# A change to a kernel

A Trainium2 kernel in raw Bass. Each change is traced through the code before it is run; then its result is given, and at the end why.

## The inputs

The reference program's inputs, by name, type and shape:

~~~text
L0_attn_hidden_states: float32 [1, 2048, 512]
L0_attn_q_w: float32 [512, 512]
L0_attn_q_b: float32 [512]
L0_attn_k_w: float32 [512, 512]
L0_attn_k_b: float32 [512]
L0_attn_v_w: float32 [512, 512]
L0_attn_v_b: float32 [512]
L0_attn_o_w: float32 [512, 512]
L0_attn_o_b: float32 [512]
L0_ffn_sw1: float32 [256, 512]
L0_ffn_swg: float32 [256, 512]
L0_ffn_sw2: float32 [512, 256]
L0_ffn_rw1: float32 [16, 256, 128]
L0_ffn_rwg: float32 [16, 256, 128]
L0_ffn_rw2: float32 [16, 128, 256]
L0_ffn_Wg: float32 [16, 512]
L0_ffn_Wdown: float32 [128, 512]
L0_ffn_Wup: float32 [512, 128]
L0_ffn_biases: float32 [16]
L1_attn_w_qkv: float32 [512, 1536]
L1_attn_w_out: float32 [512, 512]
L1_attn_q_gamma: float32 [32]
L1_attn_k_gamma: float32 [32]
L1_ffn_w_router: float32 [512]
L1_ffn_wq: float32 [512, 2048]
L1_ffn_bq: float32 [2048]
L1_ffn_wk: float32 [512, 1024]
L1_ffn_bk: float32 [1024]
L1_ffn_wv: float32 [512, 1024]
L1_ffn_bv: float32 [1024]
L1_ffn_wo: float32 [2048, 512]
L1_ffn_w_gate: float32 [512, 2048]
L1_ffn_w_up: float32 [512, 2048]
L1_ffn_w_down: float32 [2048, 512]
L1_ffn_ln1_w: float32 [512]
L1_ffn_ln2_w: float32 [512]
~~~

## The kernel

This version passes the check below. Parts that the changes do not touch are left out, as marked.

~~~python
from contextlib import ExitStack
import numpy as np
import concourse.bass as bass
from concourse import mybir
P = 128
F32 = mybir.dt.float32
F32R = mybir.dt.float32r
BF16 = mybir.dt.bfloat16
U32 = mybir.dt.uint32
I32 = mybir.dt.int32
ALU = mybir.AluOpType
ACT = mybir.ActivationFunctionType
AX = mybir.AxisListType.X
T = 2048
D = 512
NT = T // P
NC = D // P
TB = 512
NB = T // TB
BT = TB // P
# ... lines 21 to 25 left out
EXPERTS, TOPK, LAT, HID = 16, 8, 128, 256
ROUTE_SCALE = 2.5
WINDOW = 1024
SEL = T // 8
NS = SEL // P
NHQ, NHK, HDF = 16, 8, 128
INTER = 2048
def raw(ap):
    return ap.bitcast(F32)
class Chain:
    def __init__(self, eng, sem):
        self.eng, self.sem, self.n = eng, sem, 0
    def done(self, ins):
        self.n += 1
        ins.then_inc(self.sem, 1)
        self.eng.wait_ge(self.sem, self.n)
def mm3(pe, out, parts, start=True, stop=True, **kw):
    last = None
    for n, ((ah, al), (bh, bl)) in enumerate(parts):
        end = n == len(parts) - 1
        pe.matmul(out, ah, bh, start=start and n == 0, stop=False, **kw)
        pe.matmul(out, ah, bl, start=False, stop=False, **kw)
        last = pe.matmul(out, al, bh, start=False, stop=stop and end, **kw)
    return last
def mm32(pe, out, parts, start=True, stop=True, **kw):
    last = None
    for n, (a, b) in enumerate(parts):
        last = pe.matmul(out, a, b, start=start and n == 0, stop=stop and n == len(parts) - 1, **kw)
# ... lines 54 to 57 left out
    def sb(self, name, shape, dt=F32):
        return self.stack.enter_context(self.nc.sbuf_tensor(self.tag + name, shape, dt))
# ... lines 60 to 63 left out
def stage_constants(nc, G, first_loads):
    zeroed, made, blocks = G.sem("const_zeroed"), G.sem("const_made"), G.sem("const_blocks")
    with nc.Block() as block:
        @block.sync
        def _(sp):
            first_loads(sp)
        @block.gpsimd
        def _(pool):
            pool.memset(G.ident[:, :], 0.0)
            pool.memset(G.upper[:, :], 0.0)
            pool.memset(G.strict[:, :], 1.0)
            pool.memset(G.lower[:, :], 0.0).then_inc(zeroed, 1)
            pool.wait_ge(zeroed, 1)
            pool.affine_select(out=G.ident[:, :], in_=G.ident[:, :], compare_op=ALU.not_equal, fill=1.0,
                               base=0, pattern=[[-1, P]], channel_multiplier=1).then_inc(made, 1)
            pool.affine_select(out=G.upper[:, :], in_=G.upper[:, :], compare_op=ALU.is_ge, fill=NEG,
                               base=0, pattern=[[1, P]], channel_multiplier=-1).then_inc(made, 1)
            pool.affine_select(out=G.lower[:, :], in_=G.lower[:, :], compare_op=ALU.is_ge, fill=NEG,
                               base=0, pattern=[[-1, P]], channel_multiplier=1).then_inc(made, 1)
            pool.affine_select(out=G.strict[:, :], in_=G.strict[:, :], compare_op=ALU.is_gt, fill=0.0,
                               base=0, pattern=[[1, P]], channel_multiplier=-1).then_inc(made, 1)
        @block.vector
        def _(dve):
            dve.memset(G.headmask[:, :], 0.0).then_inc(blocks, 1)
            dve.memset(G.ones[:, :], 1.0)
            dve.memset(G.ksb[:, :, :], 0.0)
            dve.wait_ge(blocks, 1)
            for j in range(P // HD):
                dve.memset(G.headmask[j * HD:(j + 1) * HD, j * HD:(j + 1) * HD], 1.0)
            dve.wait_ge(made, 4)
            dve.tensor_copy(G.identb[:, :], G.ident[:, :])
            dve.tensor_copy(G.identr[:, :], G.ident[:, :]).then_inc(blocks, 1)
            dve.wait_ge(blocks, 2)
class SplitWeights:
    def __init__(self, G, M, tag, jobs, cols=1024, ring=2, stage=None, first=0, held=0):
        self.ring, self.first, self.held = ring, first, held
        self.w_in = [G.sem(f"{tag}w_in{n}") for n in range(ring)]
        self.w_hi, self.w_lo = G.sem(tag + "w_hi"), G.sem(tag + "w_lo")
        self.pieces, self.upto = [], []
        for hi, lo, src in jobs:
# ... lines 104 to 110 left out
    def at(self, n):
        return self.stage[:, (n + self.first) % self.ring, 0:self.pieces[n][0].shape[1]]
    def load(self, queue, first=0, end=None):
        for n in range(first, len(self.pieces) if end is None else end):
            src = self.pieces[n][2]
            if n >= self.ring:
                queue.wait_ge(self.w_lo, n - self.ring + 1)
            queue.dma_start(self.at(n).rearrange("p (c n) -> p c n", c=src.shape[1]), src
                            ).then_inc(self.w_in[n % self.ring], 16)
    def high(self, act, first=0, end=None):
        for n in range(first, len(self.pieces) if end is None else end):
            hi = self.pieces[n][0]
            if n >= self.held:
                act.wait_ge(self.w_in[n % self.ring], 16 * ((n - self.held) // self.ring + 1))
            act.activation(hi, self.at(n), ACT.Copy).then_inc(self.w_hi, 1)
    def low(self, dve, first=0, end=None):
        for n in range(first, len(self.pieces) if end is None else end):
            hi, lo = self.pieces[n][:2]
            dve.wait_ge(self.w_hi, n + 1)
            dve.tensor_tensor(lo, self.at(n), raw(hi), ALU.subtract).then_inc(self.w_lo, 1)
    def ready(self, pe, job):
        pe.wait_ge(self.w_lo, self.upto[job])
TOKEN_GROUPS = ((0, 2), (2, 4), (4, 8), (8, 12), (12, 16))
def load_tokens(queue, G, I, n):
    a, z = TOKEN_GROUPS[n]
    queue.dma_start(G.X[:, a:z, :], I["x"].rearrange("(t p) d -> p t d", p=P)[:, a:z, :]).then_inc(G.x_in[n], 16)
def stage_keys(nc, G, I, S, weights):
    x_in = G.x_in
    assert TOKEN_GROUPS[-1][1] == NT
    gb_in = G.sem("kv_gb_in")
    group_at = {a: n for n, (a, _) in enumerate(TOKEN_GROUPS)}
# ... lines 142 to 176 stand in the diff
            return h[:, c * k:(c + 1) * k], l[:, c * k:(c + 1) * k]
        def x(t, c):
            cols = slice(t * P, (t + 1) * P)
            return xTh[:, c, cols], xTl[:, c, cols]
# ... lines 181 to 186 stand in the diff
        @block.sync
# ... lines 188 to 198 stand in the diff
            sp.wait_ge(G.wt_out, 16 * NB)
        @block.tensor
        def _(pe):
            def transposes(t):
                pe.wait_ge(xn_ready, t + 1)
                if t >= 2:
# ... lines 205 to 227 stand in the diff
                pe.wait_ge(lo_ready, (b + 1) * BT)
# ... lines 229 to 261 stand in the diff
                    for n in range(NT):
                        cols = slice((n % BT) * P, (n % BT + 1) * P)
                        last = pe.transpose(pss[SMALL][:, n * EXPERTS:(n + 1) * EXPERTS], eT(n // BT)[:, cols],
                                            G.ident[0:EXPERTS, 0:EXPERTS])
                    last.then_inc(ez_mm, 1)
                if TURNED <= t:
                    b = t - TURNED
                    if b < NB:
                        pe.wait_ge(gate_done, 1)
                        wait(pe, wt_sb, b)
# ... lines 272 to 278 stand in the diff
                cols = slice(*TOKEN_GROUPS[g])
                act.wait_ge(var_ready, g + 1)
                act.activation(sd[:, cols], ve[:, cols], ACT.Sqrt).then_inc(sd_ready, 1)
# ... lines 282 to 290 stand in the diff
                act.activation(xTh[:, :, t * P:(t + 1) * P], turned(t), ACT.Copy).then_inc(hi_ready, 1)
            def features(t):
                act.wait_ge(kx_ready, t + 1)
                if t >= 2:
                    act.wait_ge(kp_ready, t - 1)
                act.activation(ke[:, t % 2, :], kx[:, t % 2, :], ACT.Relu, scale=-1.0).then_inc(n_ready, 1)
# ... lines 297 to 302 stand in the diff
            high(0)
            weights.high(act, 1, 2)
            normal(1)
            high(1)
            weights.high(act, 2, 4)
# ... lines 308 to 310 left out
            root(2)
            for t in range(NT):
                if t in (1, 3):
                    root(3 + t // 2)
# ... lines 315 to 330 stand in the diff
                    act.activation(groot[:, :, :], gz[:, :, :], ACT.Sqrt).then_inc(root_ready, 1)
                if TURNED < t:
                    b = t - TURNED - 1
# ... lines 334 to 341 stand in the diff
            def statistics(g):
                cols = slice(*TOKEN_GROUPS[g])
                dve.wait_ge(x_in[g], 16)
                for t in range(*TOKEN_GROUPS[g]):
                    last = dve.bn_stats(stats[:, t, :], X[:, t, :])
                chain.done(last)
                for t in range(*TOKEN_GROUPS[g]):
                    last = dve.bn_aggr(mv[:, t, :], stats[:, t, :])
                chain.done(last)
                dve.tensor_scalar_add(ve[:, cols], mv[:, cols, 1], LN_EPS).then_inc(var_ready, 1)
            def scales(g):
                cols = slice(*TOKEN_GROUPS[g])
                dve.wait_ge(sd_ready, g + 1)
                chain.done(dve.reciprocal(rstd[:, cols], sd[:, cols]))
                dve.scalar_tensor_tensor(shift[:, cols], mv[:, cols, 0], -1.0, rstd[:, cols], ALU.mult, ALU.mult
                                         ).then_inc(rstd_ready, 1)
            def low(t):
# ... lines 359 to 364 stand in the diff
                chain.done(dve.tensor_scalar_add(gz[:, :, :], pss[SMALL][:, 0:NT * EXPERTS].rearrange(
                    "p (t e) -> p t e", t=NT), 1.0))
                chain.done(dve.reciprocal(gp[:, :, :], gz[:, :, :]))
                chain.done(dve.tensor_tensor(gbias[:, :, :], gp[:, :, :],
                                             gb[:, :].unsqueeze(1).to_broadcast([P, NT, EXPERTS]), ALU.add))
                for t in range(NT):
                    last = dve.max(top[:, t, :], gbias[:, t, :])
                chain.done(last)
                for t in range(NT):
                    last = dve.match_replace(grep[:, t, :], top[:, t, :], gbias[:, t, :], NEG)
                chain.done(last)
                chain.done(dve.tensor_tensor(grep[:, :, :], grep[:, :, :], gbias[:, :, :], ALU.not_equal))
                chain.done(dve.tensor_tensor(gw[:, :, :], gp[:, :, :], grep[:, :, :], ALU.mult))
                chain.done(dve.reduce_sum(gsum[:, :], gw[:, :, :], axis=AX))
                chain.done(dve.reciprocal(ginv[:, :], gsum[:, :]))
                chain.done(dve.tensor_scalar(ginv[:, :], ginv[:, :], ROUTE_SCALE, None, ALU.mult))
                dve.tensor_tensor(gz[:, :, :], gp[:, :, :], ginv[:, :].unsqueeze(2).to_broadcast([P, NT, EXPERTS]),
                                  ALU.mult).then_inc(share_ready, 1)
            def roots():
                dve.wait_ge(share_ready, 1)
                dve.wait_ge(root_ready, 1)
                chain.done(dve.tensor_scalar(groot[:, :, :], groot[:, :, :], 1e-30, None, ALU.max))
                chain.done(dve.reciprocal(gbias[:, :, :], groot[:, :, :]))
                chain.done(dve.tensor_tensor(gbias[:, :, :], gbias[:, :, :], gz[:, :, :], ALU.mult))
# ... lines 389 to 395 stand in the diff
            low(0)
            weights.low(dve, 1, 2)
            low(1)
            weights.low(dve, 2, 4)
            statistics(1)
# ... lines 401 to 425 stand in the diff
                    scales(3 + t // 2)
                if t == GATES:
# ... lines 428 to 433 stand in the diff
        eng.wait_ge(sem, value)
def looped(eng, iterations, body):
    body(0, True, False)
    with eng.Fori(1, iterations - 1) as i:
        body(i, False, False)
    body(iterations - 1, False, True)
def stage_experts(nc, G, I, S):
# ... lines 441 to 446 left out
    W = 2 * HID + 2 * LAT
    RING = 4
    LATE = 3
    with ExitStack() as stack:
        M = Memory(nc, stack, "ex_")
# ... lines 452 to 456 left out
        wh, wl = M.sb("wh", [P, 2, W], F32R), M.sb("wl", [P, 2, W], F32R)
# ... lines 458 to 460 left out
        block = stack.enter_context(nc.Block())
        acc = [G.ps[b] for b in range(NB)]
        G.acc = acc
# ... lines 464 to 486 left out
        def _(pe):
# ... lines 488 to 492 left out
            def w(par, col):
                return wh[:, par, col:col + P], wl[:, par, col:col + P]
            def xl(b):
                return xlh[:, b * TB:(b + 1) * TB], xll[:, b * TB:(b + 1) * TB]
            def gates(i, k):
# ... lines 498 to 506 left out
                mm3(pe, gate[k % 2][:, :], [(w(par, HID + half * P), xl(b))]).then_inc(g_mm, 1)
            def ups(i, k):
# ... lines 509 to 511 left out
                mm3(pe, up[k % 2][:, :], [(w(par, half * P), xl(b))]).then_inc(u_mm, 1)
            def downs(i, k, first, last):
# ... lines 514 to 517 left out
                mm3(pe, acc[b][:, :], [(w(par, 2 * HID + half * P), (hh[:, s, :], hl[:, s, :]))],
                    start=first and 0 <= k < U and half == 0, stop=last and k >= U and half == 1,
                    skip_group_check=True).then_inc(down_done, 1)
# ... lines 521 to 533 left out
        def _(act):
            def latent(b):
                act.wait_ge(xl_mm, b + 1)
                act.activation(xlh[:, b * TB:(b + 1) * TB], acc[b][:, :], ACT.Copy).then_inc(xl_hi, 1)
            def split(i, e):
# ... lines 539 to 541 left out
                act.activation(wh[:, e % 2, :], ws[:, e % 2, :], ACT.Copy).then_inc(w_hi, 1)
# ... lines 543 to 547 left out
            def high(i, k):
                n = i * 2 * U + k
                act.wait_ge(h_done, n + 1)
                wait(act, down_done, n - RING + 1)
                act.activation(hh[:, k % RING, :], h[:, k % RING, :], ACT.Copy).then_inc(hh_done, 1)
# ... lines 553 to 569 left out
        def _(pool):
            def split(i, e):
                n = i * 2 + e
                pool.wait_ge(w_hi, n + 1)
                pool.tensor_tensor(wl[:, e % 2, :], ws[:, e % 2, :], raw(wh[:, e % 2, :]), ALU.subtract).then_inc(w_lo, 1)
            def low(i, k):
                n = i * 2 * U + k
                pool.wait_ge(hh_done, n + 1)
                wait(pool, down_done, n - RING + 1)
                pool.tensor_tensor(hl[:, k % RING, :], h[:, k % RING, :], raw(hh[:, k % RING, :]), ALU.subtract
                                   ).then_inc(hl_done, 1)
# ... lines 581 to 588 left out
        def _(dve):
# ... lines 590 to 595 left out
            for b in range(NB):
                cols = slice(b * TB, (b + 1) * TB)
                dve.wait_ge(xl_hi, b + 1)
                dve.tensor_tensor(xll[:, cols], acc[b][:, :], raw(xlh[:, cols]), ALU.subtract).then_inc(xl_lo, 1)
# ... lines 600 to 608 left out
            def hidden(i, k):
# ... lines 610 to 612 left out
                wait(dve, hl_done, n - RING + 1)
                dve.tensor_tensor(h[:, k % RING, :], up[k % 2][:, :], tt[:, k % 2, :], ALU.mult).then_inc(h_done, 1)
# ... lines 615 to 624 left out
def stage_attend0(nc, G, I):
    q_mm, e_done, r_done, qp_done, z_mm, zi_done, zs_mm, at_done, link, b_in = (
        G.sem("at_" + n) for n in ("q_mm", "e", "r", "qp", "z_mm", "zi", "zs_mm", "at", "link", "b_in"))
    n_done, nqb_done, sums_made, pair_done, second_done = (G.sem("at_" + n) for n in ("n", "nqb", "sums", "pair", "second"))
    turned, kv_hi, kv_lo, m_mm, m_hi, m_lo = (G.sem("at_" + n) for n in ("turned", "kv_hi", "kv_lo", "m_mm", "m_hi", "m_lo"))
    G.u_mm = G.sem("o0_u_mm")
    acc_hi, acc_lo = G.sem("at_acc_hi"), G.sem("at_acc_lo")
    with ExitStack() as stack:
        M = Memory(nc, stack, "at_")
        qh, ql = G.wqh, G.wql
        oh, ol = M.sb("oh", [P, NC * D], F32R), M.sb("ol", [P, NC * D], F32R)
        weights = SplitWeights(G, M, "o0s_", [
# ... lines 637 to 649 left out
        block = stack.enter_context(nc.Block())
# ... lines 651 to 657 left out
        def _(sp):
            sp.dma_start(qb[:, :], I["q_b"]).then_inc(b_in, 16)
            weights.load(sp)
        @block.tensor
        def _(pe):
# ... lines 663 to 685 left out
            def shared_part(half, name):
# ... lines 687 to 692 left out
                wh, wl = G.sw[name]
# ... lines 694 to 849 left out
def stage_output0(nc, G, I, S):
# ... lines 851 to 858 left out
    var_ready, sd_ready, rstd_ready, xn_ready, xt_ready, hi_ready, lo_ready, res_ready, link = (
        G.sem("b_" + n) for n in ("var", "sd", "rstd", "xn", "xt", "hi", "lo", "res", "link"))
    wr_in, sc_done, r_stored, plus_ready = (G.sem("b_" + n) for n in ("wr_in", "sc", "r_stored", "plus"))
    RING = 4
    xn_stored = [G.sem(f"b_xn_stored{n}") for n in range(RING)]
    with ExitStack() as stack:
        M = Memory(nc, stack, "o0_")
        w = dict(G.sw, o=(G.wqh, G.wql))
        jobs = []
        for name, src, cols in (("sw2", "sw2T", 2 * D), ("up", "wupT", D)):
# ... lines 869 to 871 left out
        weights = SplitWeights(G, M, "o0w_", jobs, cols=D, ring=NC, stage=G.stage)
        QUERIES = weights.upto[1]
        PIECES = weights.upto[2]
# ... lines 875 to 880 left out
        rstd, shift, plus = M.sb("rstd", [P, 2]), M.sb("shift", [P, 2]), M.sb("plus", [P, 2])
        xn, wr, weighed = M.sb("xn", [P, RING, D]), M.sb("wr", [P, D]), M.sb("weighed", [P, D], BF16)
# ... lines 883 to 885 left out
        block = stack.enter_context(nc.Block())
# ... lines 887 to 947 left out
        def _(pool):
# ... lines 949 to 964 left out
            for c in range(POOLED):
                part = slice(c * D, (c + 1) * D)
                src = G.stage[:, (PIECES + c) % NC, :]
# ... lines 968 to 1032 left out
        def _(act):
# ... lines 1034 to 1069 left out
            def high(t):
                act.wait_ge(xt_ready, t + 1)
                act.activation(G.xTh[:, :, t * P:(t + 1) * P], G.ps[6 + t % 2].rearrange("p (c n) -> p c n", c=NC),
                               ACT.Copy).then_inc(hi_ready, 1)
# ... lines 1074 to 1102 left out
        def _(dve):
# ... lines 1104 to 1118 left out
            def total(t):
# ... lines 1120 to 1137 left out
            def low(t):
                dve.wait_ge(hi_ready, t + 1)
                cols = slice(t * P, (t + 1) * P)
                dve.tensor_tensor(G.xTl[:, :, cols], G.ps[6 + t % 2].rearrange("p (c n) -> p c n", c=NC),
                                  raw(G.xTh[:, :, cols]), ALU.subtract).then_inc(lo_ready, 1)
# ... lines 1143 to 1187 left out
def stage_qkv(nc, G, I, S):
    names = ("q_mm", "k_mm", "v_mm", "sq", "ms", "sd", "rs", "sum", "t2", "y", "yt_mm", "hh", "hl", "v_sb", "link", "ones")
    q_mm, k_mm, v_mm, sq_done, ms_done, sd_done, rs_done, sum_done, t2_done, y_done, yt_mm, hh_done, hl_done, v_sb, link, ones_done = (
# ... lines 1191 to 1194 left out
    G.qk_out, G.v_out = qk_out, v_out
    G.maxima_sems = [G.lasting_sem("l1_" + n) for n in ("a_mm", "a_red", "nm", "mh", "m", "mr_mm", "mr_sb")]
# ... lines 1197 to 1201 left out
    G.MADE = 2 * (NT - 1 - BEGIN) + 1
# ... lines 1203 to 1205 left out
    with ExitStack() as stack:
        M = Memory(nc, stack, "qkv_")
# ... lines 1208 to 1231 left out
        G.last_heads, G.last_values = store_heads, last_values
        G.clear_semaphores()
        block = stack.enter_context(nc.Block())
# ... lines 1235 to 1268 left out
        def _(pe):
            def x(t, c):
                cols = slice(t * P, (t + 1) * P)
                return G.xTh[:, c, cols], G.xTl[:, c, cols]
# ... lines 1273 to 1315 left out
            def values(t):
                wait(pe, v_sb, t if t >= 3 else t - 1)
                if t == 0:
                    for c in range(NC):
                        pe.wait_ge(vwl_done, c + 1)
                        last = mm3(pe, G.ps[4], [(x(0, c), (w["v"][0][:, c * D:(c + 1) * D], w["v"][1][:, c * D:(c + 1) * D]))],
                                   start=c == 0, stop=c == NC - 1)
                    last.then_inc(v_mm, 1)
                else:
                    product(t, "v", value_bank(t)).then_inc(v_mm, 1)
# ... lines 1326 to 1346 left out
        def _(act):
            def high(t):
                for k in range(2):
                    act.wait_ge(yt_mm, 2 * t + k + 1)
                    if t >= 2:
                        act.wait_ge(qk_out[t % 2], 64 * (t // 2))
                    act.activation(yh[:, t % 2, k, :, :], G.ps[6 + k].rearrange("p (g n) -> p g n", g=NC),
                                   ACT.Copy).then_inc(hh_done, 1)
# ... lines 1355 to 1409 left out
        def _(pool):
            pool.memset(vs[:, :, :, HD:2 * HD], 1.0).then_inc(ones_done, 1)
            for t in range(NT):
                pool.wait_ge(rs_done, t + 1)
                for k in range(2):
                    pool.wait_ge(sum_done, 2 * t + k + 1)
                    wait(pool, yt_mm, 2 * (t - 1) + k + 1)
                    pool.tensor_tensor(y[:, k, :].rearrange("p (h d) -> p h d", h=H0),
                                       t2[:, k, :].rearrange("p (h d) -> p h d", h=H0),
                                       rs[:, t % 2, k, :].unsqueeze(2).to_broadcast([P, H0, HD]), ALU.mult).then_inc(y_done, 1)
                if t == NT // 2:
                    pool.wait_ge(y_done, 2 * (t + 1))
                    pool.memset(raw(G.k0[3 * HD:3 * HD + 2, :, :]), 1.0).then_inc(ones_done, 1)
                    pool.wait_ge(ones_done, 2)
            pool.memset(vbuf[NT - 1][:, :, HD:2 * HD], 1.0).then_inc(ones_done, 1)
# ... lines 1425 to 1427 left out
            def low(t):
                for k in range(2):
                    dve.wait_ge(hh_done, 2 * t + k + 1)
                    dve.tensor_tensor(yl[:, t % 2, k, :, :], G.ps[6 + k].rearrange("p (g n) -> p g n", g=NC),
                                      raw(yh[:, t % 2, k, :, :]), ALU.subtract).then_inc(hl_done, 1)
# ... lines 1433 to 1539 left out
def sums_of(dram, b0, b1):
    n = (b1 - b0) * H0 * TB // P
    return dram[b0:b1].rearrange("b h t -> (b h t)").rearrange("(p n) -> p n", n=n)
# ... lines 1543 to 1546 left out
def stage_attend1(nc, G, I, S):
# ... lines 1548 to 1556 left out
    s_mm, p_done, av_mm, o_sb, kones, link = (G.sem("l1_" + n) for n in ("s_mm", "p", "av_mm", "o_sb", "kones", "link"))
# ... lines 1558 to 1562 left out
    G.z1_in = G.sem("l1_z1_in")
    den2_in, rden2, rden2_out = (G.sem("l1_" + n) for n in ("den2_in", "rden2", "rden2_out"))
    w_in, w_hi, w_lo, on, ohi = (G.sem("l1_" + n) for n in ("w_in", "w_hi", "w_lo", "on", "ohi"))
# ... lines 1566 to 1573 left out
    with ExitStack() as stack:
        M = Memory(nc, stack, "l1_")
        edges, cutoff, carry, mx, nm, mrow = M.sb("edges", [P, BANK + P]), G.stage, G.carry, G.mx, G.nm, G.mrow
        before, turn = M.sb("before", [P, P]), M.sb("turn", [P, 2])
# ... lines 1578 to 1593 left out
        block = stack.enter_context(nc.Block())
# ... lines 1595 to 1724 left out
        def _(pe):
# ... lines 1726 to 1783 left out
            def values(i, u, j):
# ... lines 1785 to 1833 left out
        def _(pool):
# ... lines 1835 to 1849 left out
            def masked(i, u, j):
                par, b, keys, _, no = unit(i, u)
                kt, qa, qz = plans[b].keys[j]
                at, sign = (0, 1) if cut(b, j) == "diag" else ((qz - qa) * P, -1)
# ... lines 1854 to 2051 left out
        self.bias = M.sb("bias", [P, (NHQ + 2 * NHK) * HDF])
        self.ring, self.ring32 = G.ring, G.ring32
# ... lines 2054 to 2086 left out
def stage_output1(nc, G, I, S, R, out):
    ohi, olo, on, o_mm, res, link = (G.sem("o1_" + n) for n in ("hi", "lo", "on", "mm", "res", "link"))
# ... lines 2089 to 2093 left out
    wh, wl = G.out_wh, G.out_wl
    BANKS = 6
    with ExitStack() as stack:
        M = Memory(nc, stack, "o1_")
# ... lines 2098 to 2108 left out
        block = stack.enter_context(nc.Block())
        @block.sync
        def _(sp):
            def values(b):
                cols = slice(b * TB, (b + 1) * TB)
                sp.dma_start(o[b][:, :, :], S.o[:, cols].rearrange("(g p) t -> p g t", p=P)).then_inc(o_in[b - 1], 16)
# ... lines 2115 to 2131 left out
        def _(pool):
            for m in range(NS):
                where = bass.IndirectOffsetOnAxis(G.idx[:, m:m + 1], 0)
                pool.indirect_dma_start(R.xs[:, m, :], None, S.xn, where).then_inc(gath, 16)
                for n, name in enumerate(("cos128", "sin128")):
                    pool.indirect_dma_start(R.cs[n][:, m, :], None, I[name], where).then_inc(gath, 16)
                pool.indirect_dma_start(R.sc[:, m:m + 1], None, S.score.unsqueeze(1), where).then_inc(gath, 16)
            for sem, count in G.o_out:
                pool.wait_ge(sem, count)
            pool.dma_start(dn[:, :], sums_of(S.den, NB - 1, NB)).then_inc(den_in, 16)
            pool.wait_ge(rden, 1)
            pool.dma_start(sums_of(S.rden, NB - 1, NB), dn[:, :]).then_inc(rden_out, 16)
            pool.wait_ge(rden_out, 16)
            spread_inverses(pool, S, 3, z[:, 1, :, :], z_in[3])
            pool.wait_ge(gath, 16 * 4 * NS)
        @block.scalar
        def _(act):
            G.last_outputs(act)
            def high(b, g):
                act.wait_ge(on, (b - 1) * NC + g + 1)
                if b >= 3:
                    act.wait_ge(o_mm, (b - 1) * BT)
                act.activation(oh[b][:, g, :], o[b][:, g, :], ACT.Copy).then_inc(ohi, 1)
# ... lines 2155 to 2172 left out
            def low(b, g):
                dve.wait_ge(ohi, (b - 1) * NC + g + 1)
                dve.tensor_tensor(ol[b][:, g, :], o[b][:, g, :], raw(oh[b][:, g, :]), ALU.subtract).then_inc(olo, 1)
# ... lines 2176 to 2193 left out
        def _(pe):
            for t in range(NT):
                b, k = t // BT, t % BT
                wait(pe, res, t - BANKS + 1)
                rows = slice(k * P, (k + 1) * P)
                for g in range(NC):
                    if k == 0 and b > 0:
                        pe.wait_ge(olo, (b - 1) * NC + g + 1)
                    last = mm3(pe, G.ps[t % BANKS], [((oh[b][:, g, rows], ol[b][:, g, rows]),
                                                      (wh[:, g * D:(g + 1) * D], wl[:, g * D:(g + 1) * D]))],
                               start=g == 0, stop=g == NC - 1)
                last.then_inc(o_mm, 1)
                if t == NT - 2:
                    R.transposed(pe, G, 0)
# ... lines 2208 to 2217 left out
def stage_routed(nc, G, I, R, out):
    names = ("tab_mm", "tab", "qk_mm", "turn", "y", "hTh", "hTl", "vwh", "vwl", "v_mm", "v", "link")
    tab_mm, tab_done, qk_mm, turn_done, y_done, hTh_done, hTl_done, vwh_done, vwl_done, v_mm, v_done, link = (
# ... lines 2221 to 2239 left out
    with ExitStack() as stack:
        M = Memory(nc, stack, "ro_")
# ... lines 2242 to 2249 left out
        kT = M.far("kT", [P, NHK, SEL])
# ... lines 2251 to 2264 left out
        at = lambda name, shape, offset, dt=F32R: nc.alloc_sbuf_tensor_at("ro_" + name, shape, dt, offset=offset)
# ... lines 2266 to 2292 left out
        block = stack.enter_context(nc.Block())
# ... lines 2294 to 2354 left out
        def _(pe):
# ... lines 2356 to 2361 left out
            def values(n):
                u, m = vunits[n]
                rows = slice(m * P, (m + 1) * P)
                wait(pe, v_done, n - 1)
                if n == 0:
                    pe.wait_ge(hTl_done, NS)
                for c in range(NC):
                    if m == 0:
                        pe.wait_ge(vwl_done, u * NC + c + 1)
                    _, hi, low = value_piece(u * NC + c)
                    last = mm3(pe, G.ps[4 + n % 2], [((hTh[:, c, rows], hTl[:, c, rows]), (hi, low))], start=c == 0, stop=c == NC - 1)
                last.then_inc(v_mm, 1)
# ... lines 2374 to 2404 left out
            def attend(h):
# ... lines 2406 to 2410 left out
                pe.matmul(out[:, P:2 * P], v[:, 1, cols], pt[:, h % 2, 2 * P:3 * P], start=False, stop=True,
                          skip_group_check=True).then_inc(av_mm, 1)
# ... lines 2413 to 2479 left out
        def _(act):
# ... lines 2481 to 2503 left out
            def probabilities(h):
                for m in range(NS):
# ... lines 2506 to 2508 left out
                    act.activation(pr[:, h % 3, m * P:(2 * m + 1) * P], G.ps[SB[h % 3]][:, m * P:(2 * m + 1) * P], ACT.Exp,
                                   bias=nm[:, h % 3, m:m + 1], scale=scale,
# ... lines 2511 to 2515 left out
            def output(h):
                act.wait_ge(av_mm, h + 1)
                act.activation(qT[:, h, :], G.ps[4 + h % 2][:, 0:SEL], ACT.Copy).then_inc(o_done, 1)
            def output_high(h):
                act.wait_ge(o_done, h + 1)
                act.activation(oTh[h // 8][:, h % 8, :], qT[:, h, :], ACT.Copy).then_inc(oh_done, 1)
# ... lines 2522 to 2532 left out
            def gate_up_high(fb, n):
# ... lines 2534 to 2542 left out
                act.activation(hi, whole, ACT.Identity, scale=ln).then_inc(guh_done, 1)
# ... lines 2544 to 2560 left out
            def turned_high(j):
                fb, m = divmod(j, NS)
                act.wait_ge(mt_mm, j + 1)
                act.activation(mTh[:, fb * 4:(fb + 1) * 4, m * P:(m + 1) * P], G.ps[6 + j % 2].rearrange("p (i n) -> p i n", i=HB),
                               ACT.Copy).then_inc(mh_done, 1)
            def down_high(f):
# ... lines 2567 to 2570 left out
                act.activation(hi, whole, ACT.Copy).then_inc(wdh_act, 1)
# ... lines 2572 to 2587 left out
        def _(dve):
# ... lines 2589 to 2600 left out
            def value(n):
                u, m = vunits[n]
                cols = slice(u * BANK, (u + 1) * BANK)
                dve.wait_ge(v_mm, n + 1)
                dve.tensor_tensor(v[:, m, cols], G.ps[4 + n % 2], R.bias[:, cols], ALU.add).then_inc(v_done, 1)
            for m in range(NS):
                cols = slice(m * P, (m + 1) * P)
                dve.wait_ge(hTh_done, m + 1)
                dve.tensor_tensor(hTl[:, :, cols], hT[:, :, cols], raw(hTh[:, :, cols]), ALU.subtract).then_inc(hTl_done, 1)
# ... lines 2610 to 2616 left out
            def weight_low(h):
                whole, hi, low = wo[h]
                dve.wait_ge(woh_done, h + 1)
                dve.tensor_tensor(low, whole, raw(hi), ALU.subtract).then_inc(wol_dve, 1)
            def maxima(h):
                dve.wait_ge(s_mm, h + 1)
                wait(dve, p_done, NS * (h - 2))
                for m in range(NS):
                    dve.tensor_reduce(nm[:, h % 3, m:m + 1], G.ps[SB[h % 3]][:, m * P:(2 * m + 1) * P], AX, ALU.max, negate=True
                                      ).then_inc(link, 1)
                    chain.n += 1
                dve.wait_ge(link, chain.n)
# ... lines 2629 to 2636 left out
            def output_low(h):
                dve.wait_ge(oh_done, h + 1)
                dve.tensor_tensor(oTl[:, h, :], qT[:, h, :], raw(oTh[h // 8][:, h % 8, :]), ALU.subtract).then_inc(ol_done, 1)
            def gate_up_low(fb, n):
                whole, hi, low, ln = gu_piece(fb, n)
                dve.wait_ge(guh_done, fb * 2 * NC + n + 1)
                dve.scalar_tensor_tensor(low, whole, ln, raw(hi), ALU.mult, ALU.subtract).then_inc(gul_done, 1)
# ... lines 2644 to 2655 left out
            for m in range(NS):
                dve.wait_ge(wo_mm, m + 1)
                dve.tensor_tensor(x1[:, m, :], G.ps[m], xs[:, m, :], ALU.add).then_inc(x1_done, 1)
            for m in range(NS):
                dve.wait_ge(hh_done, m + 1)
                dve.tensor_tensor(hT2l[:, :, m * P:(m + 1) * P], G.ps[6 + m].rearrange("p (c n) -> p c n", c=NC),
                                  raw(hT2h[:, :, m * P:(m + 1) * P]), ALU.subtract).then_inc(hl_done, 1)
            dve.wait_ge(sq_done, NS)
            dve.tensor_scalar(R.ms[:, :], R.ms[:, :], 1.0 / D, RMS_EPS, ALU.mult, ALU.add).then_inc(R.ms_done, 1)
# ... lines 2665 to 2677 left out
            def turned_low(j):
                fb, m = divmod(j, NS)
                dve.wait_ge(mh_done, j + 1)
                dve.tensor_tensor(mTl[fb // 2][:, fb % 2 * 4:(fb % 2 + 1) * 4, m * P:(m + 1) * P], G.ps[6 + j % 2].rearrange("p (i n) -> p i n", i=HB),
                                  raw(mTh[:, fb * 4:(fb + 1) * 4, m * P:(m + 1) * P]), ALU.subtract).then_inc(ml_done, 1)
# ... lines 2683 to 2695 left out
            dve.tensor_tensor(x1[:, :, :], x1[:, :, :], xs[:, :, :], ALU.subtract).then_inc(dx_done, 1)
# ... lines 2697 to 2706 left out
        self.xn = dram("layer1_xn", [T, D])
# ... lines 2708 to 2717 left out
        M = Memory(nc, stack)
        self.banks = stack.enter_context(nc.psum_tensor("banks", [P, 8, BANK], F32))
        self.ps = [self.banks[:, i, :] for i in range(8)]
        self.ident, self.identb = M.sb("ident", [P, P]), M.sb("identb", [P, P], BF16)
# ... lines 2722 to 2724 left out
        self.ones = M.sb("ones", [P, P])
        kvb_at = nc.sbuf_base
        self.kvb, self.ksb = M.sb("kvb", [P, NC, P]), M.sb("ksb", [P, NC, P // HD])
        def inside(name, at, shape, dt=F32):
# ... lines 2729 to 2736 left out
    def sem(self, name):
        self.sems.append(self.nc.alloc_semaphore(name=name))
        return self.sems[-1]
# ... lines 2740 to 2746 left out
def program(nc, I, out):
    S = Scratch(nc)
    with ExitStack() as stack:
        G = Globals(nc, stack)
        with ExitStack() as features:
            M = Memory(nc, features)
            G.xTh, G.xTl = M.sb("xTh", [P, NC, T], F32R), M.sb("xTl", [P, NC, T], F32R)
            latent, later = ExitStack(), ExitStack()
            ML = Memory(nc, later)
# ... lines 2756 to 2768 stand in the diff
                    weights.load(sp, 0, 2)
                    load_tokens(sp, G, I, 1)
                    weights.load(sp, 2, 4)
                stage_constants(nc, G, first_loads)
                stage_keys(nc, G, I, S, weights)
            with ExitStack() as tokens:
                MX = Memory(nc, tokens)
                G.acch_at = nc.sbuf_base
                G.acch, G.accl = MX.sb("acch", [P, T], F32R), MX.sb("accl", [P, T], F32R)
                wqh_at = nc.sbuf_base
                G.wqh, G.wql = MX.sb("wqh", [P, NC * D], F32R), MX.sb("wql", [P, NC * D], F32R)
                G.vraw = nc.alloc_sbuf_tensor_at("vraw", [P, NC, D], F32, offset=wqh_at)
# ... lines 2781 to 2783 left out
                G.X_at = nc.sbuf_base
                G.X = MX.sb("tokens", [P, NT, D])
# ... lines 2786 to 2866 left out
def kernel(**inputs):
# ... lines 2868 to 2872 left out
    dram = {name: nc.dram_tensor(name + "_in", a.shape, mybir.dt.from_np(a.dtype), kind="ExternalInput").ap()
# ... lines 2874 to 2879 left out
~~~

## The check

Each version is built for the chip and then run in the instruction-level simulator with its race detector on. The run must end, and the outputs must be finite and agree with the reference within bounds. A version can fail by a data race, a semaphore race, a deadlock, NaN or inf, wrong values, a read of memory that it has not written, or a refusal by the build. The simulator fills memory that was never written with NaN and refuses most reads of bytes that still belong to an earlier tile.

## Change 1, to the kernel above

~~~diff
--- before.py
+++ after.py
@@ -142,35 +142,40 @@
     var_ready, sd_ready, rstd_ready, xn_ready, xt_ready, hi_ready, lo_ready = (
         G.sem("a_" + n) for n in ("var", "sd", "rstd", "xn", "xt", "hi", "lo"))
     logit_ready, p1 = G.sem("kv_logit"), G.sem("kv_exp")
-    k_mm, v_mm, kx_ready, e_ready, r_ready = (G.sem("kv_" + n) for n in ("k_mm", "v_mm", "kx", "e", "r"))
-    kp_ready, v_ready, kv_done, link = (G.sem("kv_" + n) for n in ("kp", "v", "done", "link"))
+    k_mm, kx_ready, e_ready, r_ready = (G.sem("kv_" + n) for n in ("k_mm", "kx", "e", "r"))
+    kp_ready, kv_done, link = (G.sem("kv_" + n) for n in ("kp", "done", "link"))
+    kh_ready, kl_ready, xh_ready, xl_ready, total_ready, gram_done, gh_ready, gl_ready, ones_made = (
+        G.sem("kv_" + n) for n in ("kh", "kl", "xh", "xl", "total", "gram", "gh", "gl", "ones"))
     bias_in, gate_done, wt_mm, wt_sb = (G.sem("kv_" + n) for n in ("bias", "gate", "wtmm", "wtsb"))
     n_ready, ez_mm = G.sem("kv_n"), G.sem("kv_ez")
     share_ready, root_ready = G.sem("kv_share"), G.sem("kv_root")
     G.wt_out = G.sem("kv_wtout")
-    RING = 4
     AHEAD = NT // 2 - 1
     GATES, ROOTS, TURNED = AHEAD + 1, AHEAD + 3, AHEAD + 5
-    K, V, SMALL, SUMS, XT = (0, 1), 2, 3, (4, 5), (6, 7)
+    GRAM, SMALL, SUMS, XT = (2, 4, 5, 1), 3, (6, 7), (6, 7)
     W1 = P + 2
     X, xTh, xTl, pss = G.X, G.xTh, G.xTl, G.ps
     with ExitStack() as stack:
         M = Memory(nc, stack, "kv_")
         stats, mv = M.sb("stats", [P, NT, 6]), M.sb("mv", [P, NT, 2])
         ve, sd, rstd, shift = (M.sb(n, [P, NT]) for n in ("ve", "sd", "rstd", "shift"))
-        xn = M.sb("xn", [P, RING, D])
-        kbb, vbb, gb = M.sb("kbb", [P, D]), M.sb("vbb", [P, D]), M.sb("gb", [P, EXPERTS])
+        kbb, gb = M.sb("kbb", [P, D]), M.sb("gb", [P, EXPERTS])
         kx, ke, kr = M.sb("kx", [P, 2, D]), M.sb("ke", [P, 2, D]), M.sb("kr", [P, 2, D])
-        kp, vv = M.sb("kp", [P, 2, D]), M.sb("vv", [P, 2, NC, W1])
+        kp, vbb = M.sb("kp", [P, 2, D]), M.sb("vbb", [P, NC, W1])
+        kh, kl = M.sb("kh", [P, 2, D], F32R), M.sb("kl", [P, 2, D], F32R)
+        xh, xl = M.sb("xh", [P, 2, D], F32R), M.sb("xl", [P, 2, D], F32R)
+        total = M.sb("total", [P, D])
+        gh, gl = (nc.alloc_sbuf_tensor_at("kv_g" + n, [P, NC, D], F32R, offset=G.X_at + at * D * 4)
+                  for n, at in (("h", NT // 2), ("l", NT // 2 + NC)))
         gz, gp = M.sb("gz", [P, NT, EXPERTS]), M.sb("gp", [P, NT, EXPERTS])
         gbias, grep = M.sb("gbias", [P, NT, EXPERTS]), M.sb("grep", [P, NT, EXPERTS])
         groot = M.sb("groot", [P, NT, EXPERTS])
         top = M.sb("top", [P, NT, 8])
         gw, gsum, ginv = M.sb("gw", [P, NT, EXPERTS]), M.sb("gsum", [P, NT]), M.sb("ginv", [P, NT])
         def eT(b):
-            return X[0:EXPERTS, b * BT, :]
+            return X[0:EXPERTS, b, :]
         def wT(b):
-            return X[0:EXPERTS, b * BT + 1, :]
+            return X[0:EXPERTS, NB + b, :]
         def w(n, c):
             h, l = G.kvw[n]
             k = h.shape[1] // NC
@@ -181,6 +186,8 @@
         def sum_of(g):
             a = g * W1 if g < NC - 1 else 0
             return pss[SUMS[g == NC - 1]][:, a:a + W1]
+        def key_bank(t):
+            return pss[GRAM[NC - 1]] if t == 1 else pss[0]
         def turned(t):
             return pss[XT[t % 2]].rearrange("p (c n) -> p c n", c=NC)
         block = stack.enter_context(nc.Block())
@@ -188,11 +195,11 @@
         def _(sp):
             load_tokens(sp, G, I, 2)
             sp.dma_start(kbb[:, :], I["k_b"].partition_broadcast(P)).then_inc(bias_in, 16)
-            sp.dma_start(vbb[:, :], I["v_b"].partition_broadcast(P)).then_inc(bias_in, 16)
             load_tokens(sp, G, I, 3)
             load_tokens(sp, G, I, 4)
+            sp.dma_start(gb[:, :], I["biases"].partition_broadcast(P)).then_inc(gb_in, 16)
+            sp.dma_start(vbb[:, :, 0:P], I["v_b"].partition_broadcast(P).rearrange("p (g n) -> p g n", g=NC)).then_inc(bias_in, 16)
             weights.load(sp, 4, None)
-            sp.dma_start(gb[:, :], I["biases"].partition_broadcast(P)).then_inc(gb_in, 16)
             for b in range(NB):
                 sp.wait_ge(wt_sb, b + 1)
                 sp.dma_start(S.wscr[:, b * TB:(b + 1) * TB], wT(b)).then_inc(G.wt_out, 16)
@@ -205,23 +212,29 @@
                     pe.wait_ge(lo_ready, t - 1)
                 for c in range(NC):
                     last = pe.transpose(pss[XT[t % 2]][:, c * P:(c + 1) * P],
-                                        xn[:, t % RING, c * P:(c + 1) * P], G.ident[:, :])
+                                        X[:, t, c * P:(c + 1) * P], G.ident[:, :])
                 last.then_inc(xt_ready, 1)
             def keys(t):
                 if t >= 2:
-                    pe.wait_ge(kx_ready, t - 1)
+                    pe.wait_ge(kx_ready, 1 if t == 2 else t)
                 pe.wait_ge(lo_ready, t + 1)
                 if t == 0:
                     for c in range(NC):
                         pe.wait_ge(weights.w_lo, c // 2 + 1)
-                        last = mm3(pe, pss[K[0]], [(x(0, c), w("k", c))], start=c == 0, stop=c == NC - 1)
+                        last = mm3(pe, key_bank(0), [(x(0, c), w("k", c))], start=c == 0, stop=c == NC - 1)
                     last.then_inc(k_mm, 1)
                 else:
-                    mm3(pe, pss[K[t % 2]], [(x(t, c), w("k", c)) for c in range(NC)]).then_inc(k_mm, 1)
-            def values(t):
-                if t >= 1:
-                    pe.wait_ge(v_ready, t)
-                mm3(pe, pss[V], [(x(t, c), w("v", c)) for c in range(NC)]).then_inc(v_mm, 1)
+                    mm3(pe, key_bank(t), [(x(t, c), w("k", c)) for c in range(NC)]).then_inc(k_mm, 1)
+            def gram(t):
+                if t == 0:
+                    pe.wait_ge(kx_ready, 2)
+                pe.wait_ge(xl_ready, t + 1)
+                pe.wait_ge(kl_ready, t + 1)
+                for c in range(NC):
+                    cols = slice(c * P, (c + 1) * P)
+                    last = mm3(pe, pss[GRAM[c]], [((xh[:, t % 2, cols], xl[:, t % 2, cols]), (kh[:, t % 2, :], kl[:, t % 2, :]))],
+                               start=t == 0, stop=t == NT - 1)
+                last.then_inc(gram_done, 1)
             def logits(b):
                 if b >= 1:
                     pe.wait_ge(p1, b)
@@ -229,33 +242,40 @@
                 cols = slice(b * TB, (b + 1) * TB)
                 mm3(pe, pss[SMALL][0:EXPERTS, :], [(w("g", c), (xTh[:, c, cols], xTl[:, c, cols])) for c in range(NC)]
                     ).then_inc(logit_ready, 1)
-            def sums_of(t):
-                pe.wait_ge(kp_ready, t + 1)
-                pe.wait_ge(v_ready, t + 1)
+            def products():
+                pe.wait_ge(total_ready, NT)
+                pe.wait_ge(bias_in, 32)
+                pe.wait_ge(ones_made, 1)
                 for g in range(NC):
-                    last = pe.matmul(sum_of(g), kp[:, t % 2, g * P:(g + 1) * P], vv[:, t % 2, g, :],
-                                     start=t == 0 and g in (0, NC - 1), stop=t == NT - 1, skip_group_check=True)
+                    pe.matmul(sum_of(g), total[:, g * P:(g + 1) * P], vbb[:, g, :], start=g in (0, NC - 1), stop=False,
+                              skip_group_check=True)
+                weights.ready(pe, 3)
+                for c in range(NC):
+                    pe.wait_ge(gl_ready, c + 1)
+                    wh, wl = w("v", c)
+                    for g in range(NC):
+                        cols = slice(g * P, (g + 1) * P)
+                        last = mm3(pe, sum_of(g)[:, 0:P], [((gh[:, c, cols], gl[:, c, cols]), (wh[:, cols], wl[:, cols]))],
+                                   start=False, stop=c == NC - 1, skip_group_check=True)
                 last.then_inc(kv_done, 1)
             transposes(0)
             keys(0)
             transposes(1)
             keys(1)
-            weights.ready(pe, 1)
             for t in range(NT):
                 if t >= 2:
                     keys(t)
                 if 2 <= t < AHEAD:
                     transposes(2 * t + 2)
                     transposes(2 * t + 3)
-                values(t)
-                if t >= 1:
-                    sums_of(t - 1)
+                if t >= 2:
+                    gram(t - 2)
                 if t < 2:
                     transposes(2 * t + 2)
                     transposes(2 * t + 3)
                 if t % 2 == 1 and t // 2 < NB:
                     if t == 1:
-                        weights.ready(pe, 2)
+                        weights.ready(pe, 1)
                     logits(t // 2)
                 if t == GATES:
                     pe.wait_ge(p1, NB)
@@ -272,7 +292,9 @@
                         for k in range(BT):
                             last = pe.transpose(pss[SMALL][0:EXPERTS, k * P:(k + 1) * P], gw[:, b * BT + k, :], G.ident[:, :])
                         last.then_inc(wt_mm, 1)
-            sums_of(NT - 1)
+            gram(NT - 2)
+            gram(NT - 1)
+            products()
         @block.scalar
         def _(act):
             def root(g):
@@ -282,9 +304,7 @@
             def normal(t):
                 if t in group_at:
                     act.wait_ge(rstd_ready, group_at[t] + 1)
-                if t >= RING:
-                    act.wait_ge(xt_ready, t - RING + 1)
-                act.activation(xn[:, t % RING, :], X[:, t, :], ACT.Identity, bias=shift[:, t:t + 1],
+                act.activation(X[:, t, :], X[:, t, :], ACT.Identity, bias=shift[:, t:t + 1],
                                scale=rstd[:, t:t + 1]).then_inc(xn_ready, 1)
             def high(t):
                 act.wait_ge(xt_ready, t + 1)
@@ -297,6 +317,11 @@
                 act.wait_ge(n_ready, t + 1)
                 act.activation(ke[:, t % 2, :], ke[:, t % 2, :], ACT.Exp, scale=-1.0).then_inc(e_ready, 1)
                 act.activation(kr[:, t % 2, :], kx[:, t % 2, :], ACT.Relu).then_inc(r_ready, 1)
+            def feature_high(t):
+                act.wait_ge(kp_ready, t + 1)
+                if t >= 2:
+                    act.wait_ge(gram_done, t - 1)
+                act.activation(kh[:, t % 2, :], kp[:, t % 2, :], ACT.Copy).then_inc(kh_ready, 1)
             root(0)
             normal(0)
             weights.high(act, 0, 1)
@@ -315,16 +340,20 @@
                 if t < AHEAD:
                     high(2 * t + 2)
                     high(2 * t + 3)
+                if t >= 1:
+                    feature_high(t - 1)
                 if t + 1 < AHEAD:
                     normal(2 * t + 4)
-                if t in (0, 2):
-                    weights.high(act, 4 + t // 2, 5 + t // 2)
+                if t in (AHEAD, AHEAD + 2):
+                    n = 4 + (t - AHEAD) // 2
+                    weights.high(act, n, n + 1)
                 features(t)
                 if t + 1 < AHEAD:
                     normal(2 * t + 5)
                 if t % 2 == 1 and t // 2 < NB:
                     b = t // 2
                     act.wait_ge(logit_ready, b + 1)
+                    act.wait_ge(xl_ready, b + 1)
                     act.activation(eT(b), pss[SMALL][0:EXPERTS, :], ACT.Exp, scale=-1.0).then_inc(p1, 1)
                 if t == ROOTS:
                     act.wait_ge(share_ready, 1)
@@ -334,8 +363,36 @@
                     if b < NB:
                         act.wait_ge(wt_mm, b + 1)
                         act.activation(wT(b), pss[SMALL][0:EXPERTS, :], ACT.Copy).then_inc(wt_sb, 1)
+            feature_high(NT - 1)
             act.wait_ge(wt_mm, NB)
             act.activation(wT(NB - 1), pss[SMALL][0:EXPERTS, :], ACT.Copy).then_inc(wt_sb, 1)
+            act.wait_ge(gram_done, NT)
+            for c in range(NC):
+                act.activation(gh[:, c, :], pss[GRAM[c]], ACT.Copy).then_inc(gh_ready, 1)
+        @block.gpsimd
+        def _(pool):
+            pool.memset(vbb[:, :, P:W1], 1.0).then_inc(ones_made, 1)
+            def token_split(t):
+                pool.wait_ge(xn_ready, t + 1)
+                if t >= 2:
+                    pool.wait_ge(gram_done, t - 1)
+                pool.tensor_copy(xh[:, t % 2, :], X[:, t, :]).then_inc(xh_ready, 1)
+                pool.wait_ge(xh_ready, t + 1)
+                pool.tensor_tensor(xl[:, t % 2, :], X[:, t, :], raw(xh[:, t % 2, :]), ALU.subtract).then_inc(xl_ready, 1)
+            def feature_total(t):
+                pool.wait_ge(kp_ready, t + 1)
+                if t == 0:
+                    pool.tensor_copy(total[:, :], kp[:, 0, :]).then_inc(total_ready, 1)
+                else:
+                    pool.wait_ge(total_ready, t)
+                    pool.tensor_tensor(total[:, :], total[:, :], kp[:, t % 2, :], ALU.add).then_inc(total_ready, 1)
+            pool.wait_ge(ones_made, 1)
+            token_split(0)
+            token_split(1)
+            for t in range(NT):
+                feature_total(t)
+                if t + 2 < NT:
+                    token_split(t + 2)
         @block.vector
         def _(dve):
             chain = Chain(dve, link)
@@ -359,6 +416,11 @@
                 dve.wait_ge(hi_ready, t + 1)
                 cols = slice(t * P, (t + 1) * P)
                 dve.tensor_tensor(xTl[:, :, cols], turned(t), raw(xTh[:, :, cols]), ALU.subtract).then_inc(lo_ready, 1)
+            def feature_low(t):
+                dve.wait_ge(kh_ready, t + 1)
+                if t >= 2:
+                    dve.wait_ge(gram_done, t - 1)
+                dve.tensor_tensor(kl[:, t % 2, :], kp[:, t % 2, :], raw(kh[:, t % 2, :]), ALU.subtract).then_inc(kl_ready, 1)
             def gates():
                 dve.wait_ge(ez_mm, 1)
                 dve.wait_ge(gb_in, 16)
@@ -389,7 +451,6 @@
                 chain.done(dve.tensor_tensor(groot[:, :, :], groot[:, :, :], gbias[:, :, :], ALU.add))
                 dve.scalar_tensor_tensor(gw[:, :, :], groot[:, :, :], 0.5, grep[:, :, :], ALU.mult, ALU.mult
                                          ).then_inc(gate_done, 1)
-            chain.done(dve.memset(vv[:, :, :, P:W1], 1.0))
             statistics(0)
             scales(0)
             weights.low(dve, 0, 1)
@@ -401,25 +462,25 @@
             scales(1)
             statistics(2)
             scales(2)
-            dve.wait_ge(bias_in, 32)
+            dve.wait_ge(bias_in, 16)
             for t in range(NT):
                 dve.wait_ge(k_mm, t + 1)
                 if t >= 2:
                     dve.wait_ge(r_ready, t - 1)
-                dve.tensor_tensor(kx[:, t % 2, :], pss[K[t % 2]], kbb[:, :], ALU.add).then_inc(kx_ready, 1)
+                dve.tensor_tensor(kx[:, t % 2, :], key_bank(t), kbb[:, :], ALU.add).then_inc(kx_ready, 1)
+                if t >= 1:
+                    feature_low(t - 1)
                 if t < AHEAD:
                     low(2 * t + 2)
                     low(2 * t + 3)
-                dve.wait_ge(v_mm, t + 1)
-                if t >= 2:
-                    dve.wait_ge(kv_done, t - 1)
-                dve.tensor_tensor(vv[:, t % 2, :, 0:P], pss[V].rearrange("p (c n) -> p c n", c=NC),
-                                  vbb[:, :].rearrange("p (c n) -> p c n", c=NC), ALU.add).then_inc(v_ready, 1)
                 dve.wait_ge(e_ready, t + 1)
                 dve.wait_ge(r_ready, t + 1)
+                if t >= 2:
+                    dve.wait_ge(total_ready, t - 1)
                 dve.tensor_tensor(kp[:, t % 2, :], ke[:, t % 2, :], kr[:, t % 2, :], ALU.add).then_inc(kp_ready, 1)
-                if t in (0, 2):
-                    weights.low(dve, 4 + t // 2, 5 + t // 2)
+                if t in (AHEAD, AHEAD + 2):
+                    n = 4 + (t - AHEAD) // 2
+                    weights.low(dve, n, n + 1)
                 if t in (0, 2):
                     statistics(3 + t // 2)
                 if t in (1, 3):
@@ -428,6 +489,10 @@
                     gates()
                 if t == ROOTS:
                     roots()
+            feature_low(NT - 1)
+            for c in range(NC):
+                dve.wait_ge(gh_ready, c + 1)
+                dve.tensor_tensor(gl[:, c, :], pss[GRAM[c]], raw(gh[:, c, :]), ALU.subtract).then_inc(gl_ready, 1)
         G.sum_of = sum_of
 def wait(eng, sem, value):
     if not isinstance(value, int) or value > 0:
@@ -2756,13 +2821,14 @@
             G.wd = tuple(Memory(nc, latent).far("wd" + n, [P, NC * LAT], F32R) for n in "hl")
             with ExitStack() as keys:
                 MK = Memory(nc, keys)
+                G.X_at = nc.sbuf_base
                 G.X = MK.sb("X", [P, NT, D])
                 G.kvw = {n: (MK.sb(f"kv_w{n}h", [P, cols], F32R), MK.sb(f"kv_w{n}l", [P, cols], F32R))
                          for n, cols in (("g", NC * EXPERTS), ("k", NC * D), ("v", NC * D))}
                 G.kvw["d"] = G.wd
                 weights = SplitWeights(G, MK, "kv_", [
                     (G.kvw[n][0], G.kvw[n][1], I[src].rearrange("(c p) n -> p c n", p=P))
-                    for n, src in (("k", "kT"), ("v", "vT"), ("g", "wgT"), ("d", "wdT"))], ring=4)
+                    for n, src in (("k", "kT"), ("g", "wgT"), ("d", "wdT"), ("v", "vT"))], ring=4)
                 G.x_in = [G.sem(f"a_x_in{n}") for n in range(len(TOKEN_GROUPS))]
                 def first_loads(sp):
                     load_tokens(sp, G, I, 0)
~~~

### Trace

**Step 1. The diff in order.**
- Semaphores: `v_mm` and `v_ready` go. `kh`, `kl`, `xh`, `xl`, `total`, `gram`, `gh`, `gl` and `ones` come. Banks become `GRAM=(2,4,5,1)`, SMALL 3, SUMS and XT both (6,7).
- Buffers: `xn` and `vv` go. `kh/kl/xh/xl`, `total` and a `[P, NC, W1]` `vbb` come. `gh/gl` lie over X tiles 8..11 and 12..15. `eT(b)` is X tile b, `wT(b)` is tile 4+b.
- `key_bank(t)`: bank 1 for t=1, else bank 0.
- SP: the `vbb` load moves behind token groups 3 and 4 and `gb`, still on `bias_in`.
- PE: transposes read X, `gram(t)` replaces values, `products()` closes the stage.
- ACT: `normal` works in place; `feature_high`; weight pieces 4, 5 at t=7, 9; `gh` copies.
- Pool: new block. DVE: `feature_low`, `bias_in` wait 32 to 16, `total_ready` wait, `gl`.
- Program: `G.X_at` is set, and the job order becomes k, g, d, v.

**Step 2. Weight order.** `keys(0)` waits `w_lo` at `c // 2 + 1`, so k holds pieces 0,1. With 1024-column pieces g is 2, d is 3 and v is 4,5. `weights.ready(pe, 1)` then means `w_lo` 3, before logits, and job 3 means 6. Pieces 2..3 are split in the prologue, 4 and 5 at t=7 and 9 on both ACT and DVE. Piece 4 reuses slot 0, and `queue.wait_ge(self.w_lo, n - self.ring + 1)` waits for 1. The counts agree.

**Step 3. X in place.** Does anything still need the raw tile? `normal(t)` waits `rstd_ready` of its group, which follows that group's statistics. PE and Pool read after `xn_ready`. `eT(0)` overwrites tile 0 at ACT t=1: `high(0)` already waited for the transpose, and `act.wait_ge(xl_ready, b + 1)` covers the Pool reads. `wT(0)` overwrites tile 4 at t=13: `feature_high(12)` waited `gram_done` 11, so `gram(10)` had `xl_ready` 11. `gh` follows `gram_done` 16, hence `xl_ready` 16. Tiles 8..15 hold neither eT nor wT. Each of gh and gl takes 4*512*4 = 8192 bytes, four tiles. These bytes are handed over in order.

**Step 4. PSUM.** Could keys overwrite an unread bank? `keys(2)` waits `kx_ready` 1 for bank 0, `keys(3)` waits 3, `keys(15)` waits 15; each is the last reader of bank 0. Bank 1 becomes GRAM[3] only after `kx_ready` 2 in `gram(0)`. Each gram bank has one group, started at t=0. `products` reuses banks 6 and 7: `total_ready` 16 follows `kp_ready` 16, which DVE gives after `low(15)`. Bank 6 takes columns 0..389 for g=0,1,2; only g=0 has start, whose bit clear spans the whole bank, so g=1,2 overwrite first and then add. g=3 starts bank 7. Mathematically, gram chunk c is x_c^T k, times the v weights, plus the feature total times the v bias, and ones columns give the key sums. The values come out right.

**Step 5. Two-slot rings.** `kh(t)` waits `gram_done` t-1, and that gram had waited `kl_ready` t-1, so both readers of the old slot are done. `kl` and `xh/xl` carry the same gram wait. `kp(t)` on DVE: Pool's read is covered by `total_ready` t-1, and ACT's by `kh_ready` t inside `feature_low(t-1)`. DVE's own earlier read, in `feature_low(t-2)`, is covered by the same `kh_ready` t: `feature_high(t-1)` waited `kp_ready` t, which DVE raises after that read. Pool's read-after-write pairs wait on `xh_ready` and `total_ready`. Pool touches only SBUF.

**Step 6. Can it lock?** Middle trip t=6: PE `keys(6)` needs `kx_ready` 6, from the start of DVE trip 5. DVE trip 4 needs `hi_ready` for tiles 10, 11, whose transposes PE issued in trip 4. `gram(4)` needs `kl_ready` 5, made in DVE trip 5 after `feature_high(4)` in ACT trip 5. Pool's `token_split(6)` needs `gram_done` 5, the same gram, and `feature_total(5)` follows; `kp(7)` needs `total_ready` 6, in DVE trip 7. No arrow returns. At t=8, `p1` 4 comes from ACT trip 7, after `logits(3)` in PE trip 7. The end runs gram(14), gram(15), products, with gl behind gh. No cycle shows.

**Step 7. Bias semaphore.** The SP queue holds `sp.dma_start(kbb[:, :], ...).then_inc(bias_in, 16)`, token groups 3 and 4, `gb`, then `sp.dma_start(vbb[:, :, 0:P], ...).then_inc(bias_in, 16)`. No wait stands between these. Before, DVE waited for 32, the sum of both, which no mixture can meet early. Now it has `dve.wait_ge(bias_in, 16)`, then reads `kbb` in `tensor_tensor(kx..., key_bank(t), kbb[:, :], ALU.add)`. Must those 16 be kbb's?

The Trainium skill's DMA page says a DMA's 16 arrive as separate increments per DMA engine, that completion is not FIFO per issuing queue, and that two DMAs in flight on one semaphore can satisfy a wait before the first has landed. For example, 15 from kbb and 1 from vbb make 16 with a share of kbb missing.

**Step 8. Does something else order them?** An order would need SP to wait for kbb, or for something downstream of DVE's 16-wait, before issuing vbb. `load_tokens` has no wait, and the first `queue.wait_ge(self.w_lo, ...)` stands in `weights.load(sp, 4, None)`, after the vbb start. Moving vbb three DMAs back changes issue order only. On the DVE side, the waits before the read (`x_in[2]`, `k_mm`) say nothing of bias_in's contributors. By contrast, `x_in[n]` and `w_in[n]` are one semaphore per in-flight transfer, and `gb_in` is its own. PE's wait for 32 is sound. The suspicion stands: the wait for 16 can be met by different increments, and the kbb read then has no proven order with its write.

**Step 9. Remaining places.** The Pool memset of `vbb[:, :, P:W1]` and the DMA to `0:P` are disjoint, and PE waits `ones_made` 1. `total` and `vbb` are both plain fp32 operands, 130 columns wide. Space: removed 8192+4160+2048 = 14400, added 2080+16384+2048 = 20512, a growth of 6112 bytes; the total cannot be formed from the printed lines.

**Step 10. Weighing.** The in-place X, gram banks, rings and product algebra hold. The fault is `dve.wait_ge(bias_in, 16)` with two unordered DMAs raising `bias_in`. It exists in the program's structure on every schedule, so a detector of ambiguous waits should report it before any value matters. A detector treating one queue as ordered would let it pass; a report as a data race on `kbb` is the lesser alternative. The forecast is a semaphore race.

Verdict before the run: it fails with a semaphore race (chance of passing: 11 in 100).

### Result

The version failed with a semaphore race.

~~~text
SemaphoreRace: DVE (I-1262) waits for semaphore $140 kv_bias >= 16, which can be met by SP (I-113) (incremented it to 16) and also by SP (I-117) (incremented it to 32): on hardware the wait may pass after either.
~~~

## Trying a fix

Steps 7 and 8 found it. SP (I-113) is the `kbb` load, SP (I-117) the `vbb` load; both raise `kv_bias`, on which DVE (I-1262) waits for 16. A separate semaphore for `vbb` keeps the early `kbb` wait and the late load.

~~~diff
--- before.py
+++ after.py
@@ -148,4 +148,5 @@
         G.sem("kv_" + n) for n in ("kh", "kl", "xh", "xl", "total", "gram", "gh", "gl", "ones"))
     bias_in, gate_done, wt_mm, wt_sb = (G.sem("kv_" + n) for n in ("bias", "gate", "wtmm", "wtsb"))
+    vb_in = G.sem("kv_vb_in")
     n_ready, ez_mm = G.sem("kv_n"), G.sem("kv_ez")
     share_ready, root_ready = G.sem("kv_share"), G.sem("kv_root")
@@ -199,5 +200,5 @@
             load_tokens(sp, G, I, 4)
             sp.dma_start(gb[:, :], I["biases"].partition_broadcast(P)).then_inc(gb_in, 16)
-            sp.dma_start(vbb[:, :, 0:P], I["v_b"].partition_broadcast(P).rearrange("p (g n) -> p g n", g=NC)).then_inc(bias_in, 16)
+            sp.dma_start(vbb[:, :, 0:P], I["v_b"].partition_broadcast(P).rearrange("p (g n) -> p g n", g=NC)).then_inc(vb_in, 16)
             weights.load(sp, 4, None)
             for b in range(NB):
@@ -245,5 +246,5 @@
             def products():
                 pe.wait_ge(total_ready, NT)
-                pe.wait_ge(bias_in, 32)
+                pe.wait_ge(vb_in, 16)
                 pe.wait_ge(ones_made, 1)
                 for g in range(NC):
~~~

After the patch `bias_in` has one contributor, `kbb`, and `vb_in` has one, `vbb`; DVE and PE each wait for the full 16 of the load they read. The new risks are one more semaphore against a limit whose use is not printed, and a later race or wrong value that the first report hid, for instance in the `gh`/`gl` overlay. The traced orders of X, the banks and the rings hold, so passing is likely. Chance of passing: 85 in 100.

The patched version passed the check.

The run confirms that the `bias_in` fault was the one that stopped the check, and that no other fault which this check reports lay hidden behind it; it does not show what a chip does, since the patched version was not run on one. The patch cures the fault. It gives up no overlap and no part of the change, and costs one more semaphore. The printed lines show no other place to mend.

## Why change 1 failed

The deciding rule comes from the Trainium skill's DMA page: completion is not FIFO per issuing engine, and two DMAs in flight on one semaphore can pass a wait before the first has fully landed. Before the change DVE waited for the whole sum of both loads, which no partial mix reaches. After the change it waits for 16 of the 32, so a chip could read stale or unwritten `kbb` rows. This is possible rather than certain, and not run.

The trace in hindsight. Steps 7 and 8 decided it, and they hold. Step 9 is false in "both plain fp32 operands, 130 columns wide": each `vbb` slice is 130 wide, but `total` is [P, 512] and is fed in slices of 128. The byte count there recounts correctly: 14400 removed, 20512 added, 6112 more. Step 2's piece numbers rest partly on left-out lines of `SplitWeights`. The patched version keeps the in-place X, the gram banks, the rings and the overlay of `gh` and `gl`, so the simulator objects to none of them; that proves nothing for a chip.

To carry over. When a wait on a semaphore raised by several DMAs asks for less than their full sum, check that something orders the start of each DMA it does not count after that wait or after the completion of the DMAs it counts, or give each DMA its own semaphore; a later place on the same queue is no order of completion.
